# A change to a kernel

A Trainium2 kernel in raw Bass. Each change is traced through the code before it is run; then its result is given, and at the end why.

## The inputs

The reference program's inputs, by name, type and shape:

~~~text
x: float32 [8, 256, 128]
ctx_2048: float32 [8, 1601, 256]
mask_BxS2_if0: int32 [8, 1601]
mask_BxS2_ik0: int32 [8, 1601]
L0_attn_Wk: float32 [32, 128]
L0_attn_Wv: float32 [32, 128]
L0_attn_Wq: float32 [32, 128]
L0_attn_Wo: float32 [128, 32]
L0_attn_ckw: float32 [32, 4]
L0_attn_ckb: float32 [32]
L0_attn_cvw: float32 [32, 4]
L0_attn_cvb: float32 [32]
L0_attn_cqw: float32 [32, 4]
L0_attn_cqb: float32 [32]
L0_attn_mW1: float32 [32, 32]
L0_attn_mW2: float32 [32, 32]
L0_attn_aW: float32 [32, 128]
L0_attn_ab: float32 [32]
L0_attn_eW: float32 [32, 128]
L0_attn_eb: float32 [32]
L0_attn_tW: float32 [32, 128]
L0_attn_tb: float32 [32]
L0_attn_norm_g: float32 [128]
L0_attn_gW: float32 [128, 128]
L0_attn_gb: float32 [128]
L0_xattn_W_in: float32 [128, 128]
L0_xattn_b_in: float32 [128]
L0_xattn_g_res: float32 [128]
L0_xattn_g_init: float32 [256]
L0_ffn_Wr: float32 [128, 64]
L0_ffn_br: float32 [64]
L0_ffn_Wup: float32 [64, 128, 32]
L0_ffn_bup: float32 [64, 32]
L0_ffn_Wgate: float32 [64, 128, 32]
L0_ffn_bgate: float32 [64, 32]
L0_ffn_Wdown: float32 [64, 32, 128]
L0_ffn_bdown: float32 [64, 128]
L1_attn_W_qkv: float32 [128, 384]
L1_attn_b_qkv: float32 [384]
L1_attn_W_out: float32 [128, 128]
L1_attn_b_out: float32 [128]
L1_xattn_Wq: float32 [128, 1024]
L1_xattn_Wkv: float32 [256, 2048]
L1_xattn_null_kv: float32 [2, 64]
L1_xattn_Wout: float32 [1024, 128]
L1_xattn_ln_scale: float32 [128]
L1_xattn_ln_bias: float32 [128]
L1_ffn_router_w: float32 [128, 16]
L1_ffn_router_b: float32 [16]
L1_ffn_w_gate: float32 [16, 128, 176]
L1_ffn_w_up: float32 [16, 128, 176]
L1_ffn_w_down: float32 [16, 176, 128]
L1_ffn_sw_gate: float32 [128, 176]
L1_ffn_sw_up: float32 [128, 176]
L1_ffn_sw_down: float32 [176, 128]
L2_attn_wq0: float32 [128, 128]
L2_attn_wq1: float32 [128, 128]
L2_attn_wk0: float32 [128, 128]
L2_attn_wk1: float32 [128, 128]
L2_attn_wv: float32 [128, 128]
L2_attn_wo: float32 [128, 128]
L2_attn_l0: float32 [8]
L2_attn_l1: float32 [8]
L2_attn_l2: float32 [8]
L2_attn_l3: float32 [8]
L2_attn_ln_w: float32 [16, 8]
L2_attn_ln_b: float32 [16, 8]
L2_xattn_b: float32 [1]
L2_ffn_slot_init: float32 [64, 128]
L2_ffn_w1: float32 [256, 64]
L2_ffn_b1: float32 [64]
L2_ffn_w2: float32 [64, 64]
L2_ffn_b2: float32 [64]
L2_ffn_tau: float32 [1]
L2_ffn_Wih: float32 [384, 128]
L2_ffn_Whh: float32 [384, 128]
L2_ffn_bih: float32 [384]
L2_ffn_bhh: float32 [384]
L2_ffn_wq: float32 [128, 32]
L2_ffn_bq: float32 [32]
L2_ffn_wk: float32 [128, 32]
L2_ffn_bk: float32 [32]
L2_ffn_wv: float32 [128, 128]
L2_ffn_bv: float32 [128]
L2_ffn_ln_g: float32 [128]
L2_ffn_ln_b: float32 [128]
L2_ffn_wvp: float32 [128, 128]
L2_ffn_bvp: float32 [128]
L2_ffn_wo: float32 [128, 128]
L2_ffn_bo: float32 [128]
L3_attn_W_attn: float32 [128, 384]
L3_attn_b_attn: float32 [384]
L3_attn_W_proj: float32 [128, 128]
L3_attn_b_proj: float32 [128]
L3_xattn_w_qkv: float32 [384, 128]
L3_xattn_w_proj: float32 [128, 128]
L3_xattn_b_proj: float32 [128]
L3_ffn_w_gate: float32 [384, 128]
L3_ffn_w_up: float32 [384, 128]
L3_ffn_w_down: float32 [128, 384]
~~~

## The kernel

This version passes the check below. Parts that the changes do not touch are left out, as marked.

~~~python
from contextlib import ExitStack
import concourse.bass as bass
from concourse import mybir
F32 = mybir.dt.float32
BF16 = mybir.dt.bfloat16
I32 = mybir.dt.int32
ALU = mybir.AluOpType
ACT = mybir.ActivationFunctionType
AX = mybir.AxisListType
P = 128
B = 8
S = 256
D = 128
T = B * S
NT = T // P
BT = S // P
BANK = 512
SC = 1601
CD = 256
# ... lines 20 to 22 left out
class Chain:
    def __init__(self, eng, sem):
        self.eng, self.sem, self.n = eng, sem, 0
    def __call__(self, ins):
        self.n += 1
        ins.then_inc(self.sem, 1)
        self.eng.wait_ge(self.sem, self.n)
class Env:
    def __init__(self, nc, dram, ctx):
        self.nc, self.dram = nc, dram
        self.ctx_parts = None
        self.x_tok = ctx.enter_context(nc.sbuf_tensor("x_tok", [P, NT, D], F32))
        self.x_feat = ctx.enter_context(nc.sbuf_tensor("x_feat", [P, T], F32))
        self.branch = ctx.enter_context(nc.sbuf_tensor("branch", [P, NT, D], F32))
        self.ident = ctx.enter_context(nc.sbuf_tensor("ident", [P, P], F32))
        self.ps = ctx.enter_context(nc.psum_tensor("ps", [P, 8, BANK], F32))
        self.arena = ctx.enter_context(nc.sbuf_tensor("arena", [P, ARENA], F32))
        self.top = 0
# ... lines 41 to 60 left out
    def __init__(self, tile, pieces):
        self.tile, self.at = tile, {}
        col = 0
        for name, rows, cols in pieces:
            self.at[name] = (rows, col, cols)
            col += cols
# ... lines 67 to 72 left out
    def __init__(self, env, ctx, name):
        self.env, self.nc, self.ctx, self.name = env, env.nc, ctx, name
        self.sems = []
        ctx.callback(self.clear)
    def sb(self, name, shape, dt=F32):
        self.ctx.callback(self.env.release, self.env.top)
        return self.env.take(shape, dt)
    def sem(self, name):
        self.sems.append(self.nc.alloc_semaphore(f"{self.name}_{name}"))
        return self.sems[-1]
# ... lines 83 to 89 left out
    x_tok, x_feat, ident, ps = env.x_tok, env.x_feat, env.ident, env.ps
    with ExitStack() as ctx:
        st = Stage(env, ctx, "load")
# ... lines 93 to 112 left out
    x_tok, x_feat, branch, ident, ps = env.x_tok, env.x_feat, env.branch, env.ident, env.ps
    with ExitStack() as ctx:
        st = Stage(env, ctx, name)
# ... lines 116 to 119 left out
        dve_own, moments_ready, std_ready = st.sem("dve_own"), st.sem("moments_ready"), st.sem("std_ready")
# ... lines 121 to 163 left out
LAYOUT = {}
STAGE_FUNCS = {}
EXTRA = {}
HM = 32
CH = 64
NCH = S // CH
# ... lines 170 to 192 left out
    ps, x_feat = env.ps, env.x_feat
    W = m["W"]
    with ExitStack() as ctx:
        st = Stage(env, ctx, "mem_in")
# ... lines 197 to 201 left out
        loaded, proj_ready, gate_in = st.sem("loaded"), st.sem("proj_ready"), st.sem("gate_in")
# ... lines 203 to 205 left out
        dve_own, act_own = st.sem("dve_own"), st.sem("act_own")
# ... lines 207 to 302 left out
    ps = env.ps
    W = m["W"]
    last = c == NCH - 1
    cut = lambda name: m[name][:, :].rearrange("p (b c t) -> p b c t", c=NCH, t=CH)[:, :, c, :]
    kT, v2T, qT, qA, qB, A, Bc = (cut(n) for n in ("kT", "v2T", "qT", "qA", "qB", "A", "Bc"))
    M, R, E = cut("M"), cut("R"), cut("E")
    bank = lambda n, rows=HM, w=CH: ps[0:rows, n, :].rearrange("p (b t) -> p b t", t=w)
    with ExitStack() as ctx:
        st = Stage(env, ctx, f"chunk{c}")
        feat = lambda n: st.sb(n, [HM, B, CH])
        sig, h0, tmp, dsilu, dp, da, h, hA, hB = (feat(n) for n in
                                                  ("sig", "h0", "tmp", "dsilu", "dp", "da", "h", "hA", "hB"))
# ... lines 315 to 329 left out
        dve_own = st.sem("dve_own")
        block = st.block()
        ident = env.ident
# ... lines 333 to 450 left out
    ps = env.ps
    W = m["W"]
    with ExitStack() as ctx:
        st = Stage(env, ctx, "mem_out")
# ... lines 455 to 458 left out
        dve_own = st.sem("dve_own")
# ... lines 460 to 494 left out
        st = Stage(env, ctx, "mem")
# ... lines 496 to 499 left out
        for n, low in (("M", "soft_a"), ("R", "soft_b")):
# ... lines 501 to 537 left out
    ps, x_feat, x_tok, branch = env.ps, env.x_feat, env.x_tok, env.branch
    with ExitStack() as ctx:
        st = Stage(env, ctx, "depool")
# ... lines 541 to 681 left out
GR = 64
# ... lines 683 to 706 left out
    nc, ps, x_feat, ident = env.nc, env.ps, env.x_feat, env.ident
    W = e["W"]
    with ExitStack() as ctx:
        st = Stage(env, ctx, "rank")
        prob = st.sb("prob", [P, NT, E0])
# ... lines 712 to 875 left out
    ps, x_feat, ident, branch = env.ps, env.x_feat, env.ident, env.branch
    W = e["W"]
    with ExitStack() as ctx:
        st = Stage(env, ctx, "mlp0")
# ... lines 880 to 945 left out
        st = Stage(env, ctx, "exp0")
# ... lines 947 to 971 left out
    ps, x_feat, ident, branch = env.ps, env.x_feat, env.ident, env.branch
    with ExitStack() as ctx:
        st = Stage(env, ctx, "linatt")
# ... lines 975 to 1095 left out
    ps, x_feat, ident = env.ps, env.x_feat, env.ident
    with ExitStack() as ctx:
        st = Stage(env, ctx, "route")
        buf = lambda n: st.sb(n, [P, NT, E1])
        prob, rest, eq, seen, m1, both, weight = (buf(n) for n in
                                                  ("prob", "rest", "eq", "seen", "m1", "both", "weight"))
        by_e, run = st.sb("by_e", [P, E1 * NT]), st.sb("run", [P, E1 * NT])
# ... lines 1103 to 1171 left out
    ps, x_feat, ident, branch = env.ps, env.x_feat, env.ident, env.branch
# ... lines 1173 to 1179 left out
        st = Stage(env, ctx, "mlp1")
# ... lines 1181 to 1260 left out
    def __init__(self, st, nk, tiles, vd, q_of, k_of, v_of, out_of, unroll, head_col=None, stack=None, values=None):
        self.rows = stack or P
        self.values = values
        self.unroll = unroll
        self.env, self.nc, self.ps = st.env, st.nc, st.env.ps
        self.nk, self.tiles, self.vd = nk, tiles, vd
        self.q_of, self.k_of, self.v_of, self.head_col, self.out_of = q_of, k_of, v_of, head_col, out_of
        self.groups = [tiles[i:i + 4] for i in range(0, len(tiles), 4)]
        assert len(self.groups) == 4 and nk <= SCORE_BANKS * BANK
        self.qm = st.sb("qm", [self.rows, 2, P], BF16 if stack else F32)
        self.nmax = st.sb("nmax", [P, 2, 2])
        self.nmall = st.sb("nmall", [P, 2])
        self.rsum = st.sb("rsum", [P, 2, 2])
        self.rall = st.sb("rall", [P, 2])
        self.rinv = st.sb("rinv", [P, 2])
        self.prob = st.sb("prob", [P, 2, nk])
        self.oT = st.sb("oT", [vd, 2, P])
        self.probT = [st.sb(f"probT{k}", [P, 4 * P]) for k in range(2)]
        self.qm_ready, self.s_ready, self.halves_max = st.sem("qm_ready"), st.sem("s_ready"), st.sem("halves_max")
        self.max_ready, self.exp_done, self.t_ready = st.sem("max_ready"), st.sem("exp_done"), st.sem("t_ready")
        self.even_copied, self.odd_copied = st.sem("even_copied"), st.sem("odd_copied")
        self.even_used, self.odd_used, self.o_read = st.sem("even_used"), st.sem("odd_used"), st.sem("o_read")
        self.oT_ready, self.back_turned = st.sem("oT_ready"), st.sem("back_turned")
# ... lines 1284 to 1290 left out
        qt = k % 2
# ... lines 1292 to 1297 left out
    def pe_scores(self, pe, u, k, c):
        qt = k % 2
        if c == 0:
            pe.wait_ge(self.qm_ready, u + 1)
        pe.wait_ge(self.exp_done, 2 * u + c + 1)
        lo, hi = self.half(c)
        for c0 in range(lo, hi, BANK):
            c1 = min(c0 + BANK, hi)
            ins = pe.matmul(self.flat[:, c0:c1], self.qm[:, qt, :], self.k_of(u, k, c0, c1), start=True,
                            stop=True)
        ins.then_inc(self.s_ready, 1)
    def pe_turn(self, pe, u, k, g):
        qt = k % 2
# ... lines 1311 to 1313 left out
        for i, (c, rows) in enumerate(self.groups[g]):
# ... lines 1315 to 1317 left out
    def pe_values(self, pe, u, k, g):
        pe.wait_ge(self.even_copied if g % 2 == 0 else self.odd_copied, 2 * u + g // 2 + 2)
        if g == 0:
            pe.wait_ge(self.oT_ready, u + 3)
            if self.values is not None and k % 2 == 0:
                pe.wait_ge(self.values.ready, u // 2 + 1)
        for i, (c, rows) in enumerate(self.groups[g]):
            t = 4 * g + i
            ins = pe.matmul(self.ps[0:self.vd, 6, 0:P], self.v_of(u, k, t, rows),
                            self.probT[g % 2][0:rows, i * P:(i + 1) * P],
                            start=(t == 0), stop=(t == len(self.tiles) - 1))
        ins.then_inc(self.even_used if g % 2 == 0 else self.odd_used, 1)
# ... lines 1330 to 1332 left out
    def pe_back(self, pe, k):
        pe.transpose(self.ps[:, 7, 0:self.vd], self.oT[:, k % 2, :], self.env.ident[0:self.vd, 0:self.vd]
                     ).then_inc(self.back_turned, 1)
    def pe_rest(self, pe, u, k, ahead, before=True):
# ... lines 1337 to 1354 left out
        qt = k % 2
# ... lines 1356 to 1364 left out
        spans = []
        for i, (c, rows) in enumerate(self.groups[g]):
# ... lines 1367 to 1370 left out
        for a, b, rows in spans:
# ... lines 1372 to 1383 left out
        qt = k % 2
        dve.wait_ge(self.s_ready, 2 * u + c + 5)
        lo, hi = self.half(c)
# ... lines 1387 to 1395 left out
        qt = k % 2
# ... lines 1397 to 1405 left out
    def dve_out(self, dve, u, k):
        qt = k % 2
        dve.wait_ge(self.back_turned, u + 1)
        dve.tensor_scalar(self.out_of(u, k), self.ps[:, 7, 0:self.vd], self.rinv[:, qt:qt + 1], None, ALU.mult
                          ).then_inc(self.o_read, 1)
# ... lines 1411 to 1416 left out
    def run_pool(self, pool, heads, new_head=None):
        self.start_pool(pool)
        def body(i, first):
            for j in range(self.unroll):
                if new_head:
                    new_head(i * self.unroll + j, j)
                for qt in range(2):
                    self.pool_unit(pool, 2 * (i * self.unroll + j) + qt, 2 * j + qt)
                if self.values is not None:
                    self.values.copy(pool, i * self.unroll + j, j, self)
        self.bodies(pool, heads, body, False)
    def run_pe(self, pe, heads, new_head=None):
# ... lines 1429 to 1444 left out
    def run_act(self, act, heads, new_head=None):
# ... lines 1446 to 1463 left out
    def run_dve(self, dve, heads, new_head=None):
# ... lines 1465 to 1492 left out
class HeadValues:
    def __init__(self, st, att_tiles, vd, v, heads, n_full, rest):
        self.v, self.vd, self.heads, self.n_full, self.rest = v, vd, heads, n_full, rest
        self.slots = [st.sb(f"vh{k}", [P, att_tiles, vd]) for k in range(2)]
        self.ready = st.sem("vh_ready")
    def of(self, u, k, t, rows):
        return self.slots[k // 2 % 2][0:rows, t, :]
    def copy(self, pool, h, j, att):
        pool.wait_ge(att.oT_ready, 2 * h + 1)
        src = self.v[:, bass.ds(h // self.heads % 2, 1), :, bass.ds(h % self.heads * self.vd, self.vd)]
        src = src.rearrange("p o t d -> p (o t) d")
        slot = self.slots[j % 2]
        ins = None
        for t0, t1, rows in spans_of(self.n_full, self.rest, self.slots[0].shape[1]):
            ins = pool.tensor_copy(slot[0:rows, t0:t1, :], src[0:rows, t0:t1, :])
        ins.then_inc(self.ready, 1)
def spans_of(n_full, rest, n):
    out = [(0, n_full, P), (n_full, n_full + 1, rest)]
    if n > n_full + 1:
        out.append((n_full + 1, n, P))
    return out
PARTS = 3
TERMS = ((0, 0), (1, 0), (0, 1), (2, 0), (1, 1), (0, 2))
GROUP = 8
def split_to_dram(env, name, chunks, rows, cols, stores, source=None, load=None):
    with ExitStack() as ctx:
        st = Stage(env, ctx, name)
        held = st.sb("held", [rows, 2, cols]) if load else None
        rest = st.sb("rest", [rows, 2, cols])
        part = st.sb("part", [rows, 2, PARTS, cols], BF16)
        high_ready, rest_ready, mid_ready, low_ready = (st.sem(n) for n in
                                                        ("high_ready", "rest_ready", "mid_ready", "low_ready"))
        loaded = [st.sem("loaded_even"), st.sem("loaded_odd")]
# ... lines 1526 to 1529 left out
        def _(sp):
            def fetch(i):
                if load and i < chunks:
                    if i >= 2:
                        sp.wait_ge(rest_ready, i - 1)
                    sp.dma_start(held[:, i % 2, :], load(i)).then_inc(loaded[i % 2], 16)
            fetch(0)
            for i in range(chunks):
                fetch(i + 1)
                for n, ready in enumerate((high_ready, mid_ready, low_ready)):
                    sp.wait_ge(ready, i + 1)
                    sp.dma_start(stores(i, n), part[:, i % 2, n, :]).then_inc(stored[i % 2], 16)
            for n in range(min(chunks, 2)):
                sp.wait_ge(stored[n], 48 * ((chunks - n + 1) // 2))
        @block.scalar
        def _(act):
            for i in range(chunks):
                if load:
                    act.wait_ge(loaded[i % 2], 16 * (i // 2 + 1))
                if i >= 2:
                    act.wait_ge(stored[i % 2], 48 * (i // 2))
                act.activation(part[:, i % 2, 0, :], x_of(i), ACT.Copy).then_inc(high_ready, 1)
                act.wait_ge(rest_ready, i + 1)
                act.activation(part[:, i % 2, 1, :], rest[:, i % 2, :], ACT.Copy).then_inc(mid_ready, 1)
        @block.vector
        def _(dve):
            for i in range(chunks):
# ... lines 1557 to 1559 left out
                dve.tensor_tensor(rest[:, i % 2, :], x_of(i), part[:, i % 2, 0, :], ALU.subtract).then_inc(rest_ready, 1)
                dve.wait_ge(mid_ready, i + 1)
                dve.tensor_tensor(part[:, i % 2, 2, :], rest[:, i % 2, :], part[:, i % 2, 1, :], ALU.subtract
                                  ).then_inc(low_ready, 1)
def split_context(env):
    if env.ctx_parts is not None:
        return
    env.ctx_parts = env.nc.dram_tensor("ctx_parts", (PARTS, B, D, SC), BF16, kind="Internal").ap()
    split_to_dram(env, "split_ctx", B, D, SC, lambda i, n: env.ctx_parts[n, i, :, :],
                  load=lambda i: env.dram["ctx_feat"][i, 0:D, :])
# ... lines 1570 to 1575 stand in the diff
WEIGHTS[7] = [("b", B, 1)]
def layout7(i, np):
    return {"b": np.broadcast_to(np.asarray(i["L2_xattn_b"]), (B, 1))}
LAYOUT[7] = layout7
CTX_BOTH = {"ctx": lambda i, np: np.asarray(i["ctx_2048"]),
            "ctx_feat": lambda i, np: np.asarray(i["ctx_2048"]).transpose(0, 2, 1)}
EXTRA[7] = {**CTX_BOTH, "key_mask": lambda i, np: np.asarray(i["mask_BxS2_ik0"])}
def stage7(env):
    nc, branch, x_feat = env.nc, env.branch, env.x_feat
    mask_parts = nc.dram_tensor("mask_parts", (PARTS, B, SC), BF16, kind="Internal").ap()
    q_parts = nc.dram_tensor("memory_q_parts", (PARTS, D, T), BF16, kind="Internal").ap()
    split_context(env)
    with ExitStack() as ctx:
        st = Stage(env, ctx, "memory_mask")
        W = Pack(st.sb("w", [P, slab_cols(WEIGHTS[7])]), WEIGHTS[7])
        mask_i = st.sb("mask_i", [B, SC], I32)
        mask = st.sb("mask", [B, SC])
        scaled = st.sb("scaled", [P, T])
        with ExitStack() as inner:
            sm = Stage(env, inner, "memory_term")
            loaded, own = sm.sem("loaded"), sm.sem("own")
            block = sm.block()
            @block.sync
            def _(sp):
                sp.dma_start(W.tile[:, :], env.dram["w7"]).then_inc(loaded, 16)
                sp.dma_start(mask_i[:, :], env.dram["key_mask"]).then_inc(loaded, 16)
            @block.vector
            def _(dve):
                link = Chain(dve, own)
                dve.wait_ge(loaded, 32)
                link(dve.tensor_copy(mask[:, :], mask_i[:, :]))
                link(dve.tensor_scalar(mask[:, :], mask[:, :], -1.0, 1.0, ALU.mult, ALU.add))
                dve.tensor_scalar(mask[:, :], mask[:, :], MASKED, W("b"), ALU.mult, ALU.add)
                dve.tensor_scalar(scaled[:, :], x_feat[:, :], HD2 ** -0.5, None, ALU.mult)
# ... lines 1610 to 1670 stand in the diff
INNER = 2 * HP * HW
KN = SC + 1
PAIRW = 5 * P
WEIGHTS[4] = [("pairs", P, HP * PAIRW), ("half_scale", P, 2), ("null_k", P, 1), ("null_v", P, P),
              ("wout", P, HP * D), ("ln_scale", P, D), ("ln_bias", P, D)]
def layout4(i, np):
    a = lambda n: np.asarray(i["L1_xattn_" + n])
    rep = lambda v: np.broadcast_to(v, (P, v.shape[-1]))
    wk, wv = a("Wkv")[:, 0:INNER].reshape(2, P, HP, P), a("Wkv")[:, INNER:].reshape(2, P, HP, P)
    pairs = np.stack([a("Wq").reshape(P, HP, P), wk[0], wk[1], wv[0], wv[1]], 2).reshape(P, HP * PAIRW)
    half = (np.arange(P)[:, None] // HW == np.arange(2)[None, :])
    return {"pairs": pairs, "half_scale": np.where(half, np.float32(HW ** -0.5), np.float32(0)),
# ... lines 1683 to 1687 left out
def wide_output(env, W, o):
    ps, branch, ident = env.ps, env.branch, env.ident
    with ExitStack() as ctx:
        st = Stage(env, ctx, "wide_out")
        oT = [st.sb(f"oT{k}", [P, HP * P]) for k in range(2)]
# ... lines 1693 to 1695 left out
        moments_ready, std_ready, dve_own = st.sem("moments_ready"), st.sem("std_ready"), st.sem("dve_own")
# ... lines 1697 to 1717 left out
        def _(act):
            for t in range(NT):
# ... lines 1720 to 1722 left out
                act.activation(oT[t % 2][:, :], ps[:, 2 * (t % 2):2 * (t % 2) + 2, :].rearrange("p n c -> p (n c)"),
                               ACT.Copy).then_inc(copied, 1)
# ... lines 1725 to 1747 left out
def stage4(env):
    ps, branch, x_feat = env.ps, env.branch, env.x_feat
    with ExitStack() as ctx:
        st = Stage(env, ctx, "wide")
# ... lines 1752 to 1754 left out
        tiles = key_tiles([KN])
        full = SC // P
        rest = SC - full * P
        with ExitStack() as inner:
            sa = Stage(env, inner, "wide_att")
# ... lines 1760 to 1768 left out
            att = LongAttention(
                sa, KN, tiles, HW,
                q_of=lambda u, k: q[:, k // 4, (k % 2) * P:(k % 2 + 1) * P],
# ... lines 1772 to 1797 left out
                def new_head(h, j):
                    if j % 2 == 0:
                        g = h // 2
                        pool.wait_ge(proj_done, g + 1)
                        pool.tensor_copy(wp[:, :], W("pairs")[:, bass.ds(g % HP * PAIRW, PAIRW)]
                                         ).then_inc(wp_ready, 1)
                        pool.wait_ge(even_out, EVEN * g + 1)
# ... lines 1805 to 1860 left out
                def new_head(h, j):
                    if j % 2 == 0:
                        take(act, h // 2, j, 1, lambda a, b: act.activation(a, b, ACT.Copy))
# ... lines 1864 to 1869 left out
                def new_head(h, j):
                    if j % 2 == 0:
                        take(dve, h // 2, j, 0, lambda a, b: dve.tensor_copy(a, b))
# ... lines 1873 to 1875 left out
SL = 64
# ... lines 1877 to 2137 left out
KX = SC + S
# ... lines 2139 to 2145 left out
def project_qkv(env, name, W, w_tile, w_dram, q, k, v, bias=None, scale=1.0):
    ps, x_feat = env.ps, env.x_feat
    with ExitStack() as ctx:
        st = Stage(env, ctx, name)
        loaded, q_ready, k_ready, v_ready, q_read = (st.sem(n) for n in
# ... lines 2151 to 2154 left out
        def _(sp):
            sp.dma_start(w_tile[:, :], w_dram).then_inc(loaded, 16)
        @block.tensor
        def _(pe):
            pe.wait_ge(loaded, 16)
            for w, base, sem in (("wq", 0, q_ready), ("wk", 4, k_ready)):
# ... lines 2161 to 2167 left out
            ins.then_inc(v_ready, 1)
        @block.scalar
        def _(act):
# ... lines 2171 to 2173 left out
            else:
                act.activation(q, flat(0), ACT.Copy, scale=scale).then_inc(q_read, 1)
        @block.vector
        def _(dve):
# ... lines 2178 to 2182 left out
            dve.wait_ge(v_ready, 1)
            got = ps[:, 0:4, :].rearrange("p n (t d) -> p (n t) d", d=D)
# ... lines 2185 to 2188 left out
def project_out(env, name, w_out, bias):
    ps, branch, ident = env.ps, env.branch, env.ident
    with ExitStack() as ctx:
# ... lines 2192 to 2208 left out
        def _(act):
            for g in range(4):
                act.wait_ge(turned, g + 1)
                act.activation(feat[:, g * BANK:(g + 1) * BANK], ps[:, g, :], ACT.Copy).then_inc(copied, 1)
        @block.vector
        def _(dve):
            dve.wait_ge(out_ready, 1)
            got = ps[:, 4:8, :].rearrange("p n (t d) -> p (n t) d", d=D)
            if bias is None:
                dve.tensor_copy(branch[:, :, :], got)
            else:
                dve.tensor_tensor(branch[:, :, :], got, bias[:, None, :].to_broadcast([P, NT, D]), ALU.add)
def stage10(env):
    nc, branch = env.nc, env.branch
    q_parts = nc.dram_tensor("crossself_q_parts", (PARTS, D, T), BF16, kind="Internal").ap()
    own_parts = nc.dram_tensor("crossself_k_parts", (PARTS, D, T), BF16, kind="Internal").ap()
    split_context(env)
    with ExitStack() as ctx:
# ... lines 2227 to 2229 left out
        v_own = st.sb("v_own", [P, NT, D])
        with ExitStack() as inner:
            sq = Stage(env, inner, "crossself_keys")
            q, k_own = sq.sb("q", [P, T]), sq.sb("k_own", [P, T])
            project_qkv(env, "crossself_qkv", W, wt[:, :], env.dram["w10"], q[:, :], k_own[:, :], v_own[:, :, :],
                        scale=HD3 ** -0.5)
            both = (q, k_own)
            split_to_dram(env, "split_own", 2, P, T, lambda i, n: (q_parts, own_parts)[i][n],
# ... lines 2238 to 2305 stand in the diff
HDS = D // HS
SPANS = ((0, P), (P, 3 * P))
BLOCKS = ((0, 0), (1, 0), (1, 1))
class ShortAttention:
    def __init__(self, st, sets, q_of, k_of, v, head_mask, add_terms, finish):
        self.env, self.ps, self.sets = st.env, st.env.ps, sets
        self.q_of, self.k_of, self.v, self.head_mask, self.add_terms, self.finish = (q_of, k_of, v, head_mask,
                                                                                     add_terms, finish)
        self.before_queries = None
        self.unroll = 4 * sets
        self.heads = B * HS
        self.qm = st.sb("qm", [P, 4, S])
        self.nmax = st.sb("nmax", [P, 2, 2])
        self.rsum = st.sb("rsum", [P, 4, sets, 2])
        self.prob = st.sb("prob", [P, 2, 3 * P])
        self.probT = st.sb("probT", [P, 2, 3 * P])
        self.qm_ready, self.s_ready, self.max_ready = st.sem("qm_ready"), st.sem("s_ready"), st.sem("max_ready")
        self.exp_done, self.t_ready, self.copied = st.sem("exp_done"), st.sem("t_ready"), st.sem("copied")
        self.pv_done, self.o_read, self.dve_own = st.sem("pv_done"), st.sem("o_read"), st.sem("dve_own")
    def place(self, u):
        return u // self.sets // HS, u // self.sets % HS
    def rounds(self, eng, step):
        for k in range(self.unroll):
            step(k, k, k)
        with eng.Fori(1, self.heads * self.sets // self.unroll) as i:
            for k in range(self.unroll):
                step(i * self.unroll + k, k, self.unroll)
    def run_pool(self, pool):
        pool.sem_inc(self.s_ready, 4)
        def step(u, k, before):
            b, h = self.place(u)
            pool.wait_ge(self.s_ready, u + 1)
            if self.before_queries:
                self.before_queries(pool, u, k)
            pool.tensor_tensor(self.qm[:, k % 4, :], self.q_of(k % self.sets)[:, bass.ds(b * S, S)],
                               self.head_mask[:, bass.ds(h, 1)].to_broadcast([P, S]), ALU.mult
                               ).then_inc(self.qm_ready, 1)
        self.rounds(pool, step)
    def pe_scores(self, pe, u, k):
        b, h = self.place(u)
        pe.wait_ge(self.qm_ready, u + 1)
        pe.wait_ge(self.exp_done, u + 1)
        self.add_terms(pe, k, self.ps[:, k % 2, 0:3 * P])
        for qt, (lo, hi) in enumerate(SPANS):
            ins = pe.matmul(self.ps[:, k % 2, lo:hi], self.qm[:, k % 4, qt * P:(qt + 1) * P],
                            self.k_of(k % self.sets)[:, bass.ds(b * S, hi - lo)], start=False, stop=qt == 1)
        ins.then_inc(self.s_ready, 1)
    def pe_turn(self, pe, u, k):
        pe.wait_ge(self.exp_done, u + 3)
# ... lines 2355 to 2359 left out
    def pe_values(self, pe, u, k):
        b, h = self.place(u)
        st, j = k % self.sets, k // self.sets
        pe.wait_ge(self.copied, u + 3)
        if st == 0:
            pe.wait_ge(self.o_read, u // self.sets + 3)
        for n, (qt, kt) in enumerate(BLOCKS):
            ins = pe.matmul(self.ps[:, 4 + j % 2, (2 * st + qt) * HDS:(2 * st + qt + 1) * HDS],
                            self.probT[:, k % 2, n * P:(n + 1) * P],
                            self.v[:, bass.ds(b * BT + kt, 1), bass.ds(h * HDS, HDS)],
                            start=(kt == 0), stop=(kt == qt))
        ins.then_inc(self.pv_done, 1)
    def run_pe(self, pe):
        def step(u, k, before):
            self.pe_scores(pe, u, k)
            if before >= 2:
                self.pe_turn(pe, u - 2, (k - 2) % self.unroll)
            if before >= 3:
                self.pe_values(pe, u - 3, (k - 3) % self.unroll)
        self.rounds(pe, step)
        n = self.heads * self.sets
        self.pe_turn(pe, n - 2, self.unroll - 2)
        self.pe_values(pe, n - 3, self.unroll - 3)
        self.pe_turn(pe, n - 1, self.unroll - 1)
        self.pe_values(pe, n - 2, self.unroll - 2)
        self.pe_values(pe, n - 1, self.unroll - 1)
    def run_act(self, act):
        act.sem_inc(self.exp_done, 2)
        def step(u, k, before):
            st, j = k % self.sets, k // self.sets
            act.wait_ge(self.max_ready, u + 1)
            act.wait_ge(self.t_ready, u + 1)
            if st == 0:
                act.wait_ge(self.o_read, u // self.sets + 1)
            for qt, (lo, hi) in enumerate(SPANS):
                ins = act.activation(self.prob[:, k % 2, lo:hi], self.ps[:, k % 2, lo:hi], ACT.Exp,
                                     bias=self.nmax[:, k % 2, qt:qt + 1], accum_out=self.rsum[:, j, st, qt:qt + 1])
            ins.then_inc(self.exp_done, 1)
        self.rounds(act, step)
    def run_dve(self, dve):
# ... lines 2400 to 2648 left out
FI = 384
FT = FI // P
# ... lines 2651 to 2799 left out
~~~

## The check

Each version is built for the chip and then run in the instruction-level simulator with its race detector on. The run must end, and the outputs must be finite and agree with the reference within bounds. A version can fail by a data race, a semaphore race, a deadlock, NaN or inf, wrong values, a read of memory that it has not written, or a refusal by the build. The simulator fills memory that was never written with NaN and refuses most reads of bytes that still belong to an earlier tile. The race detector takes semaphore waits and drains, with what follows from them, as order. Queue order serves between TensorE's matmuls and transposes, except in the row-tile case below; on another engine it does not order a compute instruction's write after an earlier compute instruction's read, whatever the distance. It also counts as data races, when nothing orders them, two engines on one PSUM bank and 32-partition quadrant, reads included; two matmuls from different row tiles of one tiling mode into one bank and quadrant; and two Pool instructions in which different Q7 cores both read or both write the same 16 partitions, the cores being counted from each operand's start partition. A wait on an engine's compute instruction covers its earlier compute instructions. Most reads of SBUF or PSUM bytes last written under another tensor's name are refused, padding included.

## Change 1, to the kernel above

~~~diff
--- before.py
+++ after.py
@@ -1570,6 +1570,244 @@
 def load_stack(sp, sem, dst, hd, side, source):
     for r, pair in enumerate(TERMS):
         sp.dma_start(dst[r * hd:(r + 1) * hd], source(pair[side]).rearrange("(h d) s -> d h s", d=hd)).then_inc(sem, 16)
+def load_lane(sp, sem, dst, hd, side, source):
+    for r, pair in enumerate(TERMS):
+        sp.dma_start(dst[r * hd:(r + 1) * hd], source(pair[side])).then_inc(sem, 16)
+class KeyMajorAttention:
+    def __init__(self, st, heads, hd, rows, lanes, tiles, nk, out_of):
+        self.env, self.nc, self.ps = st.env, st.nc, st.env.ps
+        self.heads, self.hd, self.rows, self.lanes, self.tiles, self.nk, self.out_of = (heads, hd, rows, lanes, tiles,
+                                                                                       nk, out_of)
+        self.steps = len(tiles)
+        self.per_batch = heads // 4
+        self.groups = B * self.per_batch
+        self.pairs = 16
+        self.lead = 8
+        self.moves = lanes
+        cut = [nk * n // 4 for n in range(5)]
+        self.chunks = list(zip(cut[:-1], cut[1:]))
+        self.slots = heads // lanes
+        self.kst = st.sb("kst", [P, 2, self.slots, nk], BF16)
+        self.qst = st.sb("qst", [P, 2, self.slots, S], BF16)
+        self.v = st.sb("v", [P, 2, self.steps, D])
+        self.vh = st.sb("vh", [P, 2, self.steps, heads, hd + 1])
+        self.prob = st.sb("prob", [P, 3, 4 * S])
+        self.oT = st.sb("oT", [P, S])
+        self.part_max = st.sb("part_max", [P, 2, 8, 4])
+        self.nmax = st.sb("nmax", [P, 8])
+        self.left = st.sb("left", [P, 8])
+        self.parts = st.sb("parts", [P, 24], BF16)
+        self.max_rows = st.sb("max_rows", [32, P], BF16)
+        self.rsum = st.sb("rsum", [P, 2, 4])
+        names = ("ones_ready", "v_loaded", "v_ready", "stacks_loaded", "s_ready", "s_free", "split_ready", "turned_max",
+                 "rows_ready", "max_loaded", "st_ready", "exp_done", "pv_done", "o_copied", "back_turned", "out_done",
+                 "bank_clear", "dve_own", "pool_own")
+        self.sem = {n: st.sem(n) for n in names}
+        self.ident_h = st.sb("ident_h", [P, P], BF16)
+    def base(self, h):
+        return 64 * (h % 2) if self.lanes == 2 else 0
+    def slot(self, h):
+        return h // self.lanes
+    def place(self, g):
+        return g // self.per_batch, g % self.per_batch * 4
+    def pairs_by(self, u):
+        return min(self.groups * self.pairs, self.pairs + self.lead + u * self.pairs // self.steps)
+    def turn_step(self, g):
+        return g * self.steps - self.lead + 3
+    def run_pool(self, pool, spans):
+        s = self.sem
+        low = 32 if self.lanes == 2 else 96
+        link = Chain(pool, s["pool_own"])
+        for base in range(0, P, P // self.lanes):
+            link(pool.memset(self.kst[base + low:base + low + 32, :, :, :], 1.0))
+            link(pool.memset(self.qst[base + low:base + low + 32, :, :, :], 1.0))
+        pool.memset(self.vh[:, :, :, :, self.hd:self.hd + 1], 1.0).then_inc(s["ones_ready"], 1)
+        pool.wait_ge(s["ones_ready"], 1)
+        for b in range(B):
+            pool.wait_ge(s["v_loaded"], (b + 1) * self.v_loads * 16)
+            if b >= 2:
+                pool.wait_ge(s["pv_done"], (b - 1) * self.per_batch * self.steps)
+            for t0, t1, rows in spans:
+                ins = pool.tensor_copy(self.vh[0:rows, b % 2, t0:t1, :, 0:self.hd],
+                                       self.v[0:rows, b % 2, t0:t1, :].rearrange("p t (h d) -> p t h d", d=self.hd))
+            ins.then_inc(s["v_ready"], 1)
+    def pe_pair(self, pe, n):
+        s = self.sem
+        g, k = n // self.pairs, n % self.pairs
+        b, h0 = self.place(g)
+        if k == 0 and h0 == 0:
+            pe.wait_ge(s["stacks_loaded"], (b + 1) * self.loads * 16)
+        if n:
+            pe.wait_ge(s["s_free"], n)
+        pair, qt, c = k // 8, k // 4 % 2, k % 4
+        lo, hi = self.chunks[c]
+        for e in range(2):
+            h = h0 + 2 * pair + e
+            r0, r1 = self.base(h), self.base(h) + self.rows
+            ins = pe.matmul(self.ps[:, 4 + e, 0:hi - lo], self.qst[r0:r1, b % 2, self.slot(h), qt * P:(qt + 1) * P],
+                            self.kst[r0:r1, b % 2, self.slot(h), lo:hi], start=True, stop=True)
+        ins.then_inc(s["s_ready"], 1)
+    def pe_turn_max(self, pe, g):
+        s = self.sem
+        pe.wait_ge(s["split_ready"], g + 1)
+        if g >= 2:
+            pe.wait_ge(s["out_done"], g - 1)
+        pe.matmul(self.ps[0:24, 7, 0:P], self.parts[:, :], self.ident_h[:, :], start=True, stop=True
+                  ).then_inc(s["turned_max"], 1)
+    def pe_scores(self, pe, u):
+        s = self.sem
+        g, t = u // self.steps, u % self.steps
+        b, h0 = self.place(g)
+        c, rows = self.tiles[t]
+        if t == 0:
+            pe.wait_ge(s["max_loaded"], (g + 1) * self.moves * 16)
+        if u >= 2:
+            pe.wait_ge(s["exp_done"], u - 1)
+        for k in range(4):
+            h = h0 + k
+            r0, r1 = self.base(h), self.base(h) + self.rows + PARTS
+            ins = pe.matmul(self.ps[0:rows, 2 * (u % 2) + k % 2, k // 2 * S:(k // 2 + 1) * S],
+                            self.kst[r0:r1, b % 2, self.slot(h), c:c + rows], self.qst[r0:r1, b % 2, self.slot(h), :],
+                            start=True, stop=True)
+        ins.then_inc(s["st_ready"], 1)
+    def pe_values(self, pe, u):
+        s = self.sem
+        g, t = u // self.steps, u % self.steps
+        b, h0 = self.place(g)
+        rows = self.tiles[t][1]
+        pe.wait_ge(s["exp_done"], u + 1)
+        if t == 0:
+            if h0 == 0:
+                pe.wait_ge(s["v_ready"], b + 1)
+            if g == 0:
+                pe.wait_ge(s["bank_clear"], 1)
+            else:
+                pe.wait_ge(s["o_copied"], g)
+        for k in range(4):
+            ins = pe.matmul(self.ps[32 * k:32 * k + self.hd + 1, 6, 0:S], self.vh[0:rows, b % 2, t, h0 + k, :],
+                            self.prob[0:rows, u % 3, k % 2 * 2 * S + k // 2 * S:k % 2 * 2 * S + k // 2 * S + S],
+                            start=(t == 0), stop=(t == self.steps - 1))
+        ins.then_inc(s["pv_done"], 1)
+    def pe_back(self, pe, g):
+        s = self.sem
+        pe.wait_ge(s["o_copied"], g + 1)
+        pe.wait_ge(s["rows_ready"], min(self.groups, g + 2))
+        if g:
+            pe.wait_ge(s["out_done"], g)
+        for qt in range(2):
+            ins = pe.transpose(self.ps[:, 7, P + qt * P:2 * P + qt * P], self.oT[:, qt * P:(qt + 1) * P],
+                               self.env.ident[:, :])
+        ins.then_inc(s["back_turned"], 1)
+    def run_pe(self, pe):
+        total = self.groups * self.steps
+        turns = {self.turn_step(g): g for g in range(1, self.groups)}
+        backs = {(g + 1) * self.steps + 2: g for g in range(self.groups - 1)}
+        for n in range(self.pairs):
+            self.pe_pair(pe, n)
+        self.pe_turn_max(pe, 0)
+        for n in range(self.pairs, self.pairs_by(0)):
+            self.pe_pair(pe, n)
+        for u in range(total):
+            self.pe_scores(pe, u)
+            for n in range(self.pairs_by(u), self.pairs_by(u + 1)):
+                self.pe_pair(pe, n)
+            if u:
+                self.pe_values(pe, u - 1)
+            if u in turns:
+                self.pe_turn_max(pe, turns[u])
+            if u in backs:
+                self.pe_back(pe, backs[u])
+        self.pe_values(pe, total - 1)
+        self.pe_back(pe, self.groups - 1)
+    def act_rows(self, act, g):
+        s = self.sem
+        act.wait_ge(s["turned_max"], g + 1)
+        if g:
+            act.wait_ge(s["max_loaded"], g * self.moves * 16)
+        act.activation(self.max_rows[0:24, :], self.ps[0:24, 7, 0:P], ACT.Copy).then_inc(s["rows_ready"], 1)
+        act.wait_ge(s["rows_ready"], g + 1)
+        b, h0 = self.place(g)
+        per = 24 // self.lanes
+        for e in range(self.lanes):
+            r0 = self.base(e) + self.rows
+            act.dma_start(self.qst[r0:r0 + PARTS, b % 2, self.slot(h0):self.slot(h0) + 4 // self.lanes, :],
+                          self.max_rows[e * per:(e + 1) * per, :]).then_inc(s["max_loaded"], 16)
+    def act_take(self, act, g):
+        s = self.sem
+        act.wait_ge(s["pv_done"], (g + 1) * self.steps)
+        if g:
+            act.wait_ge(s["back_turned"], g)
+        act.activation(self.oT[:, :], self.ps[:, 6, 0:S], ACT.Copy).then_inc(s["o_copied"], 1)
+    def run_act(self, act):
+        s = self.sem
+        total = self.groups * self.steps
+        turns = {self.turn_step(g): g for g in range(1, self.groups)}
+        self.act_rows(act, 0)
+        for u in range(total):
+            act.wait_ge(s["st_ready"], u + 1)
+            if u >= 3:
+                act.wait_ge(s["pv_done"], u - 2)
+            rows = self.tiles[u % self.steps][1]
+            act.activation(self.prob[0:rows, u % 3, :], self.ps[0:rows, 2 * (u % 2):2 * (u % 2) + 2, :].rearrange(
+                "p n c -> p (n c)"), ACT.Exp).then_inc(s["exp_done"], 1)
+            if u and u % self.steps == 0:
+                self.act_take(act, u // self.steps - 1)
+            if u in turns:
+                self.act_rows(act, turns[u])
+        self.act_take(act, self.groups - 1)
+    def dve_pair(self, dve, n):
+        s = self.sem
+        g, k = n // self.pairs, n % self.pairs
+        pair, qt, c = k // 8, k // 4 % 2, k % 4
+        lo, hi = self.chunks[c]
+        order = "p (e s q) c -> p e s q c" if self.lanes == 2 else "p (s e q) c -> p e s q c"
+        dst = self.part_max[:, g % 2, :, :].rearrange(order, e=2, s=2, q=2)[:, :, pair, qt, c]
+        dve.wait_ge(s["s_ready"], n + 1)
+        dve.tensor_reduce(dst, self.ps[:, 4:6, 0:hi - lo], AX.X, ALU.max).then_inc(s["s_free"], 1)
+    def dve_split(self, dve, link, g):
+        s = self.sem
+        dve.wait_ge(s["s_free"], (g + 1) * self.pairs)
+        link(dve.tensor_reduce(self.nmax[:, :], self.part_max[:, g % 2, :, :], AX.X, ALU.max, negate=True))
+        if g:
+            dve.wait_ge(s["turned_max"], g)
+        order = "p (e n x) -> p n e x" if self.lanes == 2 else "p (n e x) -> p n e x"
+        part = self.parts[:, :].rearrange(order, n=PARTS, e=2)
+        by_e = lambda t: t[:, :].rearrange("p (e x) -> p e x", e=2)
+        link(dve.tensor_copy(part[:, 0, :, :], by_e(self.nmax)))
+        link(dve.tensor_tensor(by_e(self.left), by_e(self.nmax), part[:, 0, :, :], ALU.subtract))
+        link(dve.tensor_copy(part[:, 1, :, :], by_e(self.left)))
+        dve.tensor_tensor(part[:, 2, :, :], by_e(self.left), part[:, 1, :, :], ALU.subtract
+                          ).then_inc(s["split_ready"], 1)
+        dve.wait_ge(s["split_ready"], g + 1)
+    def dve_out(self, dve, link, g):
+        s = self.sem
+        b, h0 = self.place(g)
+        dve.wait_ge(s["back_turned"], g + 1)
+        got = self.ps[:, 7, P:3 * P].rearrange("p (q h d) -> p q h d", q=2, h=4)
+        link(dve.reciprocal(self.rsum[:, :, :], got[:, :, :, self.hd]))
+        dve.tensor_tensor(self.out_of(b, h0).rearrange("p q (h d) -> p q h d", d=self.hd), got[:, :, :, 0:self.hd],
+                          self.rsum[:, :, :, None].to_broadcast([P, 2, 4, self.hd]), ALU.mult
+                          ).then_inc(s["out_done"], 1)
+    def run_dve(self, dve):
+        s = self.sem
+        link = Chain(dve, s["dve_own"])
+        dve.tensor_copy(self.ident_h[:, :], self.env.ident[:, :])
+        dve.memset(self.ps[:, 6, :], 0.0).then_inc(s["bank_clear"], 1)
+        dve.wait_ge(s["bank_clear"], 1)
+        total = self.groups * self.steps
+        backs = {(g + 1) * self.steps + 3: g for g in range(self.groups - 1)}
+        for n in range(self.pairs_by(0)):
+            self.dve_pair(dve, n)
+            if n % self.pairs == self.pairs - 1:
+                self.dve_split(dve, link, n // self.pairs)
+        for u in range(total):
+            for n in range(self.pairs_by(u), self.pairs_by(u + 1)):
+                self.dve_pair(dve, n)
+                if n % self.pairs == self.pairs - 1:
+                    self.dve_split(dve, link, n // self.pairs)
+            if u in backs:
+                self.dve_out(dve, link, backs[u])
+        self.dve_out(dve, link, self.groups - 1)
 H2 = 8
 HD2 = D // H2
 MASKED = -1e30
@@ -1610,61 +1848,50 @@
         split_to_dram(env, "split_mask", 1, B, SC, lambda i, n: mask_parts[n], source=lambda i: mask[:, :])
         split_to_dram(env, "split_q2", 1, P, T, lambda i, n: q_parts[n], source=lambda i: scaled[:, :])
     tiles = key_tiles([SC])
-    stack = len(TERMS) * HD2 + PARTS
+    full = SC // P
+    rest = SC - full * P
     with ExitStack() as inner:
         sa = Stage(env, inner, "memory_att")
-        kst = sa.sb("kst", [stack, 2 * GROUP, SC], BF16)
-        qst = sa.sb("qst", [stack, 2 * GROUP, S], BF16)
-        v = sa.sb("v", [P, 2, len(tiles), D])
-        loaded, stacks_loaded, ones_ready = sa.sem("loaded"), sa.sem("stacks_loaded"), sa.sem("ones_ready")
-        vh = HeadValues(sa, len(tiles), HD2, v, H2, SC // P, SC % P)
-        att = LongAttention(
-            sa, SC, tiles, HD2,
-            q_of=lambda u, k: qst[:, bass.ds(u // 2 % (2 * GROUP), 1), k % 2 * P:(k % 2 + 1) * P],
-            k_of=lambda u, k, c0, c1: kst[:, bass.ds(u // 2 % (2 * GROUP), 1), c0:c1],
-            v_of=vh.of,
-            out_of=lambda u, k: branch[:, bass.ds(u // 2 // H2 * BT + k % 2, 1), bass.ds(u // 2 % H2 * HD2, HD2)],
-            unroll=2, stack=stack, values=vh)
+        terms = len(TERMS) * HD2
+        att = KeyMajorAttention(
+            sa, H2, HD2, terms + PARTS, 1, tiles, SC,
+            out_of=lambda b, h0: branch[:, b * BT:(b + 1) * BT, h0 * HD2:(h0 + 4) * HD2])
+        s = att.sem
+        att.loads, att.v_loads = 2 * len(TERMS) + 1, 2
         block = sa.block()
-        full = SC // P
-        rest = SC - full * P
-        LOADS = 2 * len(TERMS) + 1
         @block.sync
         def _(sp):
+            def fetch(b):
+                if b:
+                    sp.wait_ge(s["stacks_loaded"], b * att.loads * 16)
+                    sp.wait_ge(s["v_loaded"], b * att.v_loads * 16)
+                if b >= 2:
+                    sp.wait_ge(s["st_ready"], (b - 1) * att.per_batch * att.steps)
+                    sp.wait_ge(s["v_ready"], b - 1)
+                n = b % 2
+                load_stack(sp, s["stacks_loaded"], att.qst[:, n, :, :], HD2, 0, lambda k: q_parts[k, :, b * S:(b + 1) * S])
+                load_stack(sp, s["stacks_loaded"], att.kst[:, n, :, :], HD2, 1, lambda k: env.ctx_parts[k, b])
+                sp.dma_start(att.kst[terms:terms + PARTS, n, :, :],
+                             mask_parts[:, b, None, :].to_broadcast([PARTS, H2, SC])).then_inc(s["stacks_loaded"], 16)
+                src = env.dram["ctx"][b, :, D:CD]
+                sp.dma_start(att.v[:, n, 0:full, :], src[0:full * P, :].rearrange("(t p) d -> p t d", p=P)
+                             ).then_inc(s["v_loaded"], 16)
+                sp.dma_start(att.v[0:rest, n, full, :], src[full * P:SC, :]).then_inc(s["v_loaded"], 16)
+            sp.wait_ge(s["ones_ready"], 1)
             for b in range(B):
-                heads = slice(b % 2 * GROUP, (b % 2 + 1) * GROUP)
-                if b:
-                    sp.wait_ge(loaded, b * 32)
-                    sp.wait_ge(stacks_loaded, b * LOADS * 16)
-                if b >= 2:
-                    sp.wait_ge(att.o_read, (b - 1) * H2 * 2 + 4)
-                load_stack(sp, stacks_loaded, qst[:, heads, :], HD2, 0, lambda n: q_parts[n, :, b * S:(b + 1) * S])
-                load_stack(sp, stacks_loaded, kst[:, heads, :], HD2, 1, lambda n: env.ctx_parts[n, b])
-                sp.dma_start(kst[stack - PARTS:stack, heads, :],
-                             mask_parts[:, b, None, :].to_broadcast([PARTS, GROUP, SC])).then_inc(stacks_loaded, 16)
-                src = env.dram["ctx"][b, :, D:CD]
-                sp.dma_start(v[:, b % 2, 0:full, :], src[0:full * P, :].rearrange("(t p) d -> p t d", p=P)
-                             ).then_inc(loaded, 16)
-                sp.dma_start(v[0:rest, b % 2, full, :], src[full * P:SC, :]).then_inc(loaded, 16)
+                fetch(b)
         @block.gpsimd
         def _(pool):
-            pool.memset(qst[stack - PARTS:stack, :, :], 1.0).then_inc(ones_ready, 1)
-            pool.wait_ge(ones_ready, 1)
-            def new_head(h, j):
-                pool.wait_ge(loaded, (h // H2) * 32 + 32)
-                pool.wait_ge(stacks_loaded, (h // H2) * LOADS * 16 + LOADS * 16)
-            att.run_pool(pool, B * H2, new_head)
+            att.run_pool(pool, spans_of(full, rest, len(tiles)))
         @block.tensor
         def _(pe):
-            def new_head(h, j):
-                pe.wait_ge(stacks_loaded, (h // H2) * LOADS * 16 + LOADS * 16)
-            att.run_pe(pe, B * H2, new_head)
+            att.run_pe(pe)
         @block.scalar
         def _(act):
-            att.run_act(act, B * H2)
+            att.run_act(act)
         @block.vector
         def _(dve):
-            att.run_dve(dve, B * H2)
+            att.run_dve(dve)
 STAGE_FUNCS[7] = stage7
 HW = 64
 HP = 8
@@ -2238,68 +2465,56 @@
                           source=lambda i: both[i][:, :])
         tiles = key_tiles([SC, S])
         own = len(tiles) - BT
-        stack = len(TERMS) * HD3
+        full = SC // P
+        rest = SC - full * P
         with ExitStack() as inner:
             sa = Stage(env, inner, "crossself_att")
-            kst = sa.sb("kst", [stack, 2 * GROUP, KX], BF16)
-            qst = sa.sb("qst", [stack, 2 * GROUP, S], BF16)
-            v = sa.sb("v", [P, 2, len(tiles), D])
-            loaded, stacks_loaded = sa.sem("loaded"), sa.sem("stacks_loaded")
-            vh = HeadValues(sa, len(tiles), HD3, v, H3, SC // P, SC % P)
-            att = LongAttention(
-                sa, KX, tiles, HD3,
-                q_of=lambda u, k: qst[:, bass.ds(u // 2 % (2 * GROUP), 1), k % 2 * P:(k % 2 + 1) * P],
-                k_of=lambda u, k, c0, c1: kst[:, bass.ds(u // 2 % (2 * GROUP), 1), c0:c1],
-                v_of=vh.of,
-                out_of=lambda u, k: branch[:, bass.ds(u // 2 // H3 * BT + k % 2, 1), bass.ds(u // 2 % H3 * HD3, HD3)],
-                unroll=2, stack=stack, values=vh)
+            att = KeyMajorAttention(
+                sa, H3, HD3, len(TERMS) * HD3, 2, tiles, KX,
+                out_of=lambda b, h0: branch[:, b * BT:(b + 1) * BT, h0 * HD3:(h0 + 4) * HD3])
+            s = att.sem
+            att.loads, att.v_loads = 6 * len(TERMS), 3
             block = sa.block()
-            full = SC // P
-            rest = SC - full * P
-            LOADS = 3 * len(TERMS)
             @block.sync
             def _(sp):
-                for g in range(B * H3 // GROUP):
-                    b, side = g // 2, g % 2
-                    heads = slice(side * GROUP, (side + 1) * GROUP)
-                    features = slice(side * GROUP * HD3, (side + 1) * GROUP * HD3)
+                def fetch(b):
+                    if b:
+                        sp.wait_ge(s["stacks_loaded"], b * att.loads * 16)
+                        sp.wait_ge(s["v_loaded"], b * att.v_loads * 16)
+                    if b >= 2:
+                        sp.wait_ge(s["st_ready"], (b - 1) * att.per_batch * att.steps)
+                        sp.wait_ge(s["v_ready"], b - 1)
+                    n = b % 2
                     tokens = slice(b * S, (b + 1) * S)
-                    if side == 0:
-                        if b:
-                            sp.wait_ge(loaded, b * 48)
-                        if b >= 2:
-                            sp.wait_ge(att.o_read, (b - 1) * H3 * 2 + 4)
-                        src = env.dram["ctx"][b, :, D:CD]
-                        sp.dma_start(v[:, b % 2, 0:full, :], src[0:full * P, :].rearrange("(t p) d -> p t d", p=P)
-                                     ).then_inc(loaded, 16)
-                        sp.dma_start(v[0:rest, b % 2, full, :], src[full * P:SC, :]).then_inc(loaded, 16)
-                        sp.dma_start(v[:, b % 2, own:, :], v_own[:, b * BT:(b + 1) * BT, :]).then_inc(loaded, 16)
-                    if g:
-                        sp.wait_ge(stacks_loaded, g * LOADS * 16)
-                    if g >= 2:
-                        sp.wait_ge(att.s_ready, (g - 1) * GROUP * 4 + 4)
-                    load_stack(sp, stacks_loaded, qst[:, heads, :], HD3, 0, lambda n: q_parts[n, features, tokens])
-                    load_stack(sp, stacks_loaded, kst[:, heads, 0:SC], HD3, 1,
-                               lambda n: env.ctx_parts[n, b, features, :])
-                    load_stack(sp, stacks_loaded, kst[:, heads, SC:KX], HD3, 1,
-                               lambda n: own_parts[n, features, tokens])
+                    for e in range(2):
+                        rows = slice(64 * e, 64 * (e + 1))
+                        side = lambda t: t.rearrange("(s e d) t -> e s d t", e=2, d=HD3)[e].rearrange("s d t -> d s t")
+                        load_lane(sp, s["stacks_loaded"], att.qst[rows, n, :, :], HD3, 0,
+                                  lambda k: side(q_parts[k, :, tokens]))
+                        load_lane(sp, s["stacks_loaded"], att.kst[rows, n, :, 0:SC], HD3, 1,
+                                  lambda k: side(env.ctx_parts[k, b]))
+                        load_lane(sp, s["stacks_loaded"], att.kst[rows, n, :, SC:KX], HD3, 1,
+                                  lambda k: side(own_parts[k, :, tokens]))
+                    src = env.dram["ctx"][b, :, D:CD]
+                    sp.dma_start(att.v[:, n, 0:full, :], src[0:full * P, :].rearrange("(t p) d -> p t d", p=P)
+                                 ).then_inc(s["v_loaded"], 16)
+                    sp.dma_start(att.v[0:rest, n, full, :], src[full * P:SC, :]).then_inc(s["v_loaded"], 16)
+                    sp.dma_start(att.v[:, n, own:, :], v_own[:, b * BT:(b + 1) * BT, :]).then_inc(s["v_loaded"], 16)
+                sp.wait_ge(s["ones_ready"], 1)
+                for b in range(B):
+                    fetch(b)
             @block.gpsimd
             def _(pool):
-                def new_head(h, j):
-                    pool.wait_ge(loaded, (h // H3) * 48 + 48)
-                    pool.wait_ge(stacks_loaded, (h // GROUP) * LOADS * 16 + LOADS * 16)
-                att.run_pool(pool, B * H3, new_head)
+                att.run_pool(pool, spans_of(full, rest, len(tiles)))
             @block.tensor
             def _(pe):
-                def new_head(h, j):
-                    pe.wait_ge(stacks_loaded, (h // GROUP) * LOADS * 16 + LOADS * 16)
-                att.run_pe(pe, B * H3, new_head)
+                att.run_pe(pe)
             @block.scalar
             def _(act):
-                att.run_act(act, B * H3)
+                att.run_act(act)
             @block.vector
             def _(dve):
-                att.run_dve(dve, B * H3)
+                att.run_dve(dve)
         project_out(env, "crossself_out", W("wproj"), W("b_proj"))
 STAGE_FUNCS[10] = stage10
 HS = 16
~~~

### Trace

1. The hunks in order.
- Hunk 1 adds `load_lane` and `KeyMajorAttention`. The class takes SBUF tiles `kst`, `qst`, `v`, `vh`, `prob`, `oT`, `part_max`, `nmax`, `left`, `parts`, `max_rows`, `rsum` and `ident_h`, and 19 semaphores. Key-major scores use banks 0-3, query-major maxima banks 4-5, values bank 6, and bank 7 holds the turned maxima and the turned output.
- Hunk 2 moves stage 7 to it with one lane: 8 heads, hd 16, rows 96+3=99.
- Hunk 3 moves stage 10 to it with two lanes: 16 heads, hd 8, rows 48. `HeadValues` is no longer used in either.

2. Stack rows, stage 7. Six terms fill rows 0-95, and the mask DMA fills `kst` rows 96-98. `low = 96` sets rows 96-127 of both stacks to 1.0. `pe_pair` reads 99 rows, so mask meets ones. `pe_scores` reads 102, so ones in `kst` 99-101 meet the negated maxima in `qst` 99-101. Stage 10 has lanes at 0 and 64 with `low = 32`. Rows 32-63 and 96-127 become ones, then DMA overwrites up to 47 and 111, leaving 48-50 and 112-114 for the maxima. `sp.wait_ge(s["ones_ready"], 1)` precedes every fetch, and the memsets are chained. All rows are written before use.

3. Load counts. Stage 7: 6+6+1 = 13 matches `2 * len(TERMS) + 1`; `v_loads` is 2. Stage 10: two lanes times three times six = 36 matches; `v_loads` is 3. Each fetch first waits for the complete previous total, so no later DMA can satisfy an earlier threshold.

4. Does fetch(2) overwrite batch 0 too early? It waits `st_ready >= per_batch*steps`, which is 26 in stage 7. That covers all batch 0 scores and the earlier PE maxima, and `v_ready >= 1` covers Pool's read of `v`. Could that wait deadlock? PE needs batch 2 (group 4) for pair 64, which is issued when `24 + (u+1)*16//13 > 64`, so u=32, after 33 scores. 26 is already met. In stage 10 per_batch is 4, so the margin is wider. This closes.

5. Row tiles in stage 10. K=48 or 51 at partitions 0 and 64 makes two row tiles. Could both write one bank? `pe_pair` uses bank `4 + e`, with lane h%2=e. `pe_scores` uses `2 * (u % 2) + k % 2`, with lane k%2 since h0 is a multiple of 4. Banks 0, 2, 4 get lane 0 and 1, 3, 5 lane 1. Bank 6 gets K=128 or 65, always the full row height. No collision.

6. Maximum loop. Chunks are 400 or 401 wide for 1601 and at most 465 for 1857, within 512 fp32. PE waits `s_free >= n` before pair n, and DVE waits `s_ready >= n+1`. The reduction yields [P,2] into `[:, :, pair, qt, c]`. Over 16 pairs all 8x4 cells are filled. `part_max[g % 2]` is reused at g+2, after the linked reduction of group g.

7. Layout of the maxima. One lane: index pair*4+e*2+q = head*2+q, and `parts` column n*8+index. The source [24,128] flattens as (n, head, q, token), the destination [3,4,256] the same way. Two lanes: row e*12+n*4+pair*2+q, sliced as 12 rows per lane, against [3,2,256]. 3072 and 1536 elements agree. Are differing shapes with equal counts accepted by the DMA builder? The Trainium skill does not say; this remains a build risk. Each side steps partitions through dim 0 only, as the Trainium skill's DMA page requires.

8. `dve_split`. Reads of `nmax` and `left` are linked before rewriting, and `parts` waits `turned_max >= g`. The last subtraction is waited through `split_ready`. `ident_h` is written by DVE before the first `split_ready`, which PE waits for.

9. `act_rows`. `max_rows` is rewritten after `max_loaded >= g*moves*16`. The DMA starts after ACT waits its own `rows_ready`. PE waits `(g+1)*moves*16` at t=0, the full count. Slots of batch b-2 have been read, since ACT waited the later `st_ready`.

10. Scores and exp. Scores u wait `exp_done >= u-1`, so exp u-2 has freed its bank pair. Exp u waits `pv_done >= u-2`, so values u-3 have freed `prob[u%3]`. Each matmul is a single start/stop group. Two in one bank use different columns, and clearing bits does not erase data. Column k%2*512 + k//2*256 is the one that values read. Key tile 12 has 65 rows throughout.

11. Bank 6. Four outputs of 17 or 9 rows start at 0, 32, 64, 96, one quadrant each, so accumulation groups are independent under the zero region described in the Trainium skill's PSUM page. Rows between are zeroed by the DVE memset, and PE waits `bank_clear`. Matmuls leave those rows' data alone, so `act_take` reads defined bytes. The next group waits `o_copied >= g`; the first take waits `pv_done >= steps`.

12. Bank 7 shared by PE, ACT and DVE. `pe_turn_max(g)` waits `out_done >= g-1`. `pe_back(g)` waits `rows_ready >= min(groups, g+2)`, so ACT finished reading group g+1's maxima before the transposes. For g=1 there is no `out_done` wait; did ACT finish reading group 0? Scores 0 waited `max_loaded`, whose DMA follows `rows_ready`. ACT for g+2 waits a turn that follows DVE's output g. ACT and DVE never read together.

13. Loop interlock with steps=13. Group 1's last pair is at u=6, turn at 8; scores of group 1 start at 13. `act_take(0)` at u=13 needs values 12, issued at u=13. Values 13 at u=14 need that take. Back 0 at u=15 needs `rows_ready` 2, made at u=8. DVE output 0 follows its pairs at u=16. Middle: g=7 turns at 86, backs at 106. Last: after total, values 207, take 15, back 15 (rows 16, `out_done` 15), output 15. With 15 steps, group g's pairs end at 15g-8, before turn 15g-5. No cycle.

14. Output. `got` is [P,2,4,32]; column hd is the sum of ones times prob. `rsum` is reused only after `back_turned`, which waited `out_done`, closing write after read. Output uses one PSUM and one SBUF input. `out_of` shapes [P,2,64] and [P,2,32] split into four heads.

15. Pool. Copy b waits full `v_loaded`, and from b=2 `pv_done >= (b-1)*per_batch*steps`, covering values of b-2. Spans (0,12,128), (12,13,65), (13,15,128) write disjoint tiles, and the ones column is untouched. Pool accesses no PSUM.

16. Space. Stage 10 goes from about 104 KB to 114 KB per partition, stage 7 from about 93 KB to 101 KB; `ARENA` is left out, so no total can be formed.

17. Weighing. No printed line gives a race, stall or wrong index. Remaining risks are arena space and the reshaping DMA at build. The riskiest new access is bank 7 across three engines, closed by `pe.wait_ge(s["rows_ready"], min(self.groups, g + 2))` with the `out_done` waits. The forecast is a pass.

Verdict before the run: it passes the check (chance of passing: 77 in 100).

### Result

The version passed the check. It also gave the right result on a Trainium2 chip.

## Why change 1 passed

A near version failed with a data race:

~~~text
PsumBankConflict: PSUM bank conflict (core 0): PE WRITE(ps) and the earlier DVE READ(ps) both use PSUM bank 7, partitions 0-31, and nothing orders them: the earlier instruction is DVE instruction #5582 and engine PE is only synchronized with DVE instructions through #5580.
Prior Instruction I-14468 : DVE TensorTensor wait:S[memory_att_dve_own]>=79 out=[dt.float32@branch_set+1792:[[2048, 128], [128, 2], [1, 64]]] in=[dt.float32@ps_set+3712:[[4096, 128], [32, 8], [1, 16]], dt.float32@arena_set+25204:[[41984, 128], [1, 8], [0, 16]]] op=AluOpType.mult  update:S[memory_att_out_done]++1
[cut]
~~~

From that version to this one:

~~~diff
--- before.py
+++ after.py
@@ -1693,4 +1693,6 @@
         pe.wait_ge(s["o_copied"], g + 1)
         pe.wait_ge(s["rows_ready"], min(self.groups, g + 2))
+        if g:
+            pe.wait_ge(s["out_done"], g)
         for qt in range(2):
             ins = pe.transpose(self.ps[:, 7, P + qt * P:2 * P + qt * P], self.oT[:, qt * P:(qt + 1) * P],
~~~

The tightest place is PSUM bank 7, columns `P:3 * P`, which the PE transposes write and `dve_out` reads. In `pe_back` the line `pe.wait_ge(s["out_done"], g)` makes output g-1 finish before the next transposes.

The near version lacks that wait. Its message names a DVE TensorTensor of `memory_att` writing `branch` at offset 1792, which is batch 7, h0=0, so group 14. Its wait of 79 agrees: 16 groups times 4 links from `dve_split`, plus 15 reciprocals. The message does not name the PE write's group, but output 14 follows `pe_back(14)` at u=197, turn 15 was issued at u=190, and the only PE write to bank 7 left after that is `pe_back(15)`.

Earlier groups were covered indirectly. `pe_turn_max(g+1)` waits `out_done >= g` and PE issues it before `pe_back(g)`. Group 15 has no turn 16, and its `rows_ready` wait is capped at 16, which says nothing about output 14. `o_copied` comes from ACT, whose `act_take` waits only on PE's `pv_done` and `back_turned`.

The deciding rule is in the message and the Trainium skill's PSUM page alike: two engines on one bank and quadrant need an order. The near version on a chip is not run; the PSUM page would expect `PSUM_COLLISION` if the accesses met. The passing version ran correctly on the chip.

The trace in hindsight. The forecast was right. Steps 12 and 13 decided it: step 12 set out bank 7's sharing, and step 13 gave the last back its wait, "rows 16, `out_done` 15"; step 17 named bank 7 as the riskiest access.

Step 4 is false in "so u=32, after 33 scores": 33*16//13 is 40, giving 64, which still excludes pair 64. The first u is 33 (34*16//13 = 41), after 34 scores. The threshold of 26 is met either way.

Step 7 left the differing DMA shapes open and step 16 the left-out `ARENA`; the result settles both for this build.

To carry over. When a PSUM bank is shared by a software-pipelined loop, check the last group separately: a wait that earlier groups get from the next group's instruction, here `pe_turn_max(g+1)`, is missing where no next group exists.
